# A change to a kernel

A Trainium2 kernel in Tile for eight cores. Each change is traced through the code before it is run; then its result is given, and at the end why.

## The inputs

From the reference program:

~~~python
kernel_name = 'mk_cond_seq_d2_seqx_r2_52c14e'
~~~

The reference program's inputs, by name, type and shape, before any split over the cores:

~~~text
x: bfloat16 [8, 512, 512]
cond_1024: bfloat16 [8, 512]
L0_cond_g1: bfloat16 [512]
L0_cond_w_ada1: bfloat16 [1024, 512]
L0_cond_b_ada1: bfloat16 [1024]
L0_cond_w_qkv: bfloat16 [1536, 512]
L0_cond_b_qkv: bfloat16 [1536]
L0_cond_w_proj: bfloat16 [512, 512]
L0_cond_b_proj: bfloat16 [512]
L0_cond_g2: bfloat16 [512]
L0_cond_w_ada2: bfloat16 [1024, 512]
L0_cond_b_ada2: bfloat16 [1024]
L0_cond_w_fc1: bfloat16 [2048, 512]
L0_cond_b_fc1: bfloat16 [2048]
L0_cond_w_fc2: bfloat16 [512, 2048]
L0_cond_b_fc2: bfloat16 [512]
L1_cond_norm1_w: bfloat16 [512]
L1_cond_film1_w: bfloat16 [512, 1024]
L1_cond_film1_b: bfloat16 [1024]
L1_cond_q_w: bfloat16 [512, 512]
L1_cond_q_b: bfloat16 [512]
L1_cond_k_w: bfloat16 [512, 512]
L1_cond_k_b: bfloat16 [512]
L1_cond_v_w: bfloat16 [512, 512]
L1_cond_v_b: bfloat16 [512]
L1_cond_proj_w: bfloat16 [512, 512]
L1_cond_proj_b: bfloat16 [512]
L1_cond_norm2_w: bfloat16 [512]
L1_cond_film2_w: bfloat16 [512, 1024]
L1_cond_film2_b: bfloat16 [1024]
L1_cond_mlp_w1: bfloat16 [512, 2048]
L1_cond_mlp_b1: bfloat16 [2048]
L1_cond_mlp_w2: bfloat16 [2048, 512]
L1_cond_mlp_b2: bfloat16 [512]
~~~

## The kernel

This version passes the check below. Parts that the changes do not touch are left out, as marked.

~~~python
from contextlib import ExitStack
from concourse import mybir
import concourse.bass as bass
from concourse.libnrt import PhysicalAddress, get_dma_mask_from_physical, logical_to_physical_core_id
from concourse.kernels.custom_comms.operand import DstId, remote_transfer
AF = mybir.ActivationFunctionType
ALU = mybir.AluOpType
AX = mybir.AxisListType
BF = mybir.dt.bfloat16
F16 = mybir.dt.float16
F32 = mybir.dt.float32
I16 = mybir.dt.int16
ALL8 = ("core_a", "core_b", "hbm")
AB = ("core_a", "core_b")
GROUPS = [list(range(8))]
def input_shard_spec():
    return {
        "x": (ALL8, None, None),
        "L0_cond_w_ada1": (ALL8, None),
        "L0_cond_b_ada1": (ALL8,),
        "L0_cond_w_ada2": (ALL8, None),
        "L0_cond_b_ada2": (ALL8,),
# ... lines 23 to 36 left out
def kernel(tc, ins, outs):
    nc = tc.nc
    out = outs[0]
    V, S, G, T = nc.vector, nc.scalar, nc.gpsimd, nc.tensor
    ET = mybir.EngineType
    L0 = lambda n: ins["L0_cond_" + n]
    L1 = lambda n: ins["L1_cond_" + n]
    with ExitStack() as es:
        es.enter_context(tc.manual_schedule())
# ... lines 46 to 50 left out
        gp = es.enter_context(tc.psum_pool(name="gp", bufs=2))
# ... lines 52 to 58 left out
        def gps(dt=F32, n=512):
            return gp.tile([128, n], dt, name="g", tag="g")
        def load(eng, pool, shape, nm, ap):
            t = pool.tile(shape, BF, name=nm)
            eng.dma_start(out=t[:], in_=ap)
            return t
# ... lines 65 to 72 left out
        def brow(nm, ap):
            return load(nc.sync, cp, [128, 512], nm, ap.partition_broadcast(128))
        def after(dma, inst):
            tc.add_manual_dep(dma.ins, inst.ins.name,
                              mybir.DependencyInfo(mybir.DependencyClass.Sync, mybir.DependencyReason.DATA),
                              reason="keep bulk loads behind a small exchange")
        idb = cp.tile([128, 128], BF, name="idb")
        idf = cp.tile([128, 128], F32, name="idf")
        idh = cp.tile([128, 128], F16, name="idh")
        onf = cp.tile([128, 128], F32, name="onf")
        onbb = cp.tile([128, 128], BF, name="onbb")
# ... lines 84 to 91 left out
        cnt = cp.tile([1, 6], F32, name="cnt")
        for i, n in enumerate((1024 * 512, 1536 * 512, 1024 * 512, 512 * 512, 2048 * 512, 2048 * 512)):
            V.memset(cnt[:, i:i + 1], 1.0 / n)
        mhalf = cp.tile([128, 4], F32, name="mhalf")
        V.memset(mhalf[:], -0.5)
        m1536 = cp.tile([128, 1], F32, name="m1536")
        V.memset(m1536[:], -1536.0)
        p1536 = cp.tile([128, 1], F32, name="p1536")
        V.memset(p1536[:], 1536.0)
        selz = cp.tile([128, 4, 32], BF, name="selz")
# ... lines 102 to 104 left out
        bmask = cp.tile([128, 32], BF, name="bmask")
# ... lines 106 to 108 left out
        def rstd_of(ss, n):
            ms = sp.tile([128, 4], F32, name="ms", tag="ms")
            G.tensor_scalar(out=ms[:, :n], in0=ss, scalar1=1e-6, scalar2=None, op0=ALU.add)
            rs = sp.tile([128, 4], F32, name="rstd", tag="rstd")
            G.tensor_tensor(out=rs[:, :n], in0=ms[:, :n], in1=mhalf[:, :n], op=ALU.pow)
            return rs
        def transpose4(src, dst, eng, pool=None):
            ps = (pool or gps)(BF)
            for k in range(4):
                T.transpose(ps[:, 128 * k:128 * k + 128], src[:, 128 * k:128 * k + 128], idb[:])
            v = ps[:].rearrange("p (k c) -> p k c", c=128)
            if eng is S:
                S.activation(dst, v, AF.Copy)
            else:
                V.tensor_copy(dst, v)
        x1a = cp.tile([1, 8, 2], F32, name="x1a")
        x1b = cp.tile([1, 8, 4], F32, name="x1b")
        e1r = st.tile([1, 8, 128], BF, name="e1r")
        e2r = cp.tile([1, 8, 640], BF, name="e2r")
        w1_ = wp.tile([128, 8192], BF, name="w1", tag="w1")
        qkvT = w1_[:, 0:6144].rearrange("p (r f) -> p r f", r=8)
        projT = w1_[:, 6144:8192].rearrange("p (r f) -> p r f", r=8)
        fc1T = wp.tile([128, 8, 1024], BF, name="fc1T", tag="w2")
        fc2T = wp.tile([128, 8, 1024], BF, name="fc2T", tag="w3")
        aw = wp.tile([128, 8, 520], BF, name="aw")
        xdT = rp.tile([128, 4, 512], BF, name="xdT", tag="b")
        turn = [0]
        ring = [(ap_, "sc"), (op_, "po"), (ap_, "sc"), (op_, "pz")]
        def sps(dt=F32, n=512):
            turn[0] += 1
            pool, tag = ring[turn[0] % len(ring)]
            return pool.tile([128, n], dt, name="sps", tag=tag)
# ... lines 141 to 146 left out
        with ss_:
            def share(dst, src, i, acq, **kw):
                kw = kw or dict(repeat="R p f -> S p R f")
                inc = cc.remote_dma_broadcast_einops(dst, src, remote_sem=cc.sems[i], **kw)
                cc.wait_inc(cc.sems[i], inc, acquire=[acq])
            junk = st.tile([128, 1024], BF, name="junk")
            acc = st.tile([128, 2], F32, name="acc")
            accb = st.tile([128, 4], F32, name="accb")
            def sums(a, c0, n, dst, i):
                ps = sps()
                T.matmul(ps[0:1, 0:n], onf[:, 0:1], a[:, 0:n], start=True, stop=True)
                x = st.tile([1, 4], F32, name="x1s%d" % i)
                r = V.tensor_tensor(out=x[:, 0:n], in0=ps[0:1, 0:n], in1=cnt[:, c0:c0 + n], op=ALU.mult)
                share(dst[:], x[:, 0:n], i, dst[:])
                return r
            V.tensor_reduce(out=acc[:, 0:1], in_=wa1[:], axis=AX.X, op=ALU.add, apply_absolute_value=True)
            S.activation(junk[:, 0:768], wqkv[:], AF.Abs, accum_out=acc[:, 1:2])
            cm = st.tile([8, 4], F32, name="cm")
# ... lines 165 to 168 left out
            xt = rp.tile([128, 4, 512], BF, name="xt")
# ... lines 170 to 178 left out
            wpj = s2.tile([128, 4, 256], BF, name="wpj")
# ... lines 180 to 182 left out
            stg = cp.tile([56, 128], BF, name="stg")
# ... lines 184 to 197 left out
            cqh = st.tile([8, 512], F16, name="cqh")
            cq = st.tile([8, 512], BF, name="cq")
            V.tensor_scalar(out=cqh[:], in0=cc_[:], scalar1=cm[:, 2:3], scalar2=1536.0, op0=ALU.mult, op1=ALU.add)
            V.tensor_scalar(out=cq[:], in0=cqh[:], scalar1=1536.0, scalar2=cm[:, 1:2], op0=ALU.subtract, op1=ALU.mult)
            cT = s2.tile([128, 2, 4, 8], BF, name="cT")
# ... lines 203 to 212 left out
            def scales(xr, n, nm):
                ps = sps()
                T.matmul(ps[:, 0:8 * n], onf[0:1, :], xr[:].rearrange("p r f -> p (r f)"), start=True, stop=True)
                isw = cp.tile([128, n], F32, name="isw" + nm)
                sw = cp.tile([128, n], F32, name="sw" + nm)
                V.tensor_reduce(out=isw[:], in_=ps[:, 0:8 * n].rearrange("p (r f) -> p f r", r=8), axis=AX.X,
                                op=ALU.add)
                V.tensor_scalar(out=isw[:], in0=isw[:], scalar1=1e-5, scalar2=None, op0=ALU.max)
                V.reciprocal(sw[:], isw[:])
                return isw, sw
            def tern(w, sc, n, nm, pool=st):
                y = pool.tile([128, n], F16, name="y" + nm)
                V.tensor_scalar(out=y[:], in0=w[:], scalar1=sc, scalar2=1536.0, op0=ALU.mult, op1=ALU.add)
                V.tensor_scalar(out=y[:], in0=y[:], scalar1=1537.0, scalar2=1535.0, op0=ALU.min, op1=ALU.max)
                return y
            def tpost(y, nb):
                ps = sps(F16, 1024)
                for j in range(nb):
                    T.transpose(ps[:, 128 * j:128 * j + 128], y[:, 128 * j:128 * j + 128], idh[:])
                return ps
            def tpevac(ps, nb, dst, eng):
                v = ps[:, 0:128 * nb].rearrange("p (j c) -> p j c", c=128)
                if eng is V:
                    V.tensor_scalar(out=dst, in0=v, scalar1=1536.0, scalar2=None, op0=ALU.subtract)
                else:
                    S.activation(dst, v, AF.Identity, bias=m1536[:, 0:1])
            ssx = st.tile([128, 4], F32, name="ssx")
# ... lines 240 to 242 left out
            xn = rp.tile([128, 4, 512], BF, name="xn", tag="a")
# ... lines 244 to 246 left out
            a1T = st.tile([128, 4, 128], BF, name="a1T")
# ... lines 248 to 253 left out
            e1 = st.tile([8, 128], BF, name="e1")
# ... lines 255 to 257 left out
            qkvS = st.tile([128, 768], BF, name="qkvS")
# ... lines 259 to 265 left out
            def tpb(srcs, nm):
                ps = sps(BF, 1024)
                for j, s in enumerate(srcs):
                    T.transpose(ps[:, 128 * j:128 * j + 128], s, idb[:])
                r = s2.tile([128, 128 * len(srcs)], BF, name=nm)
                S.activation(r[:], ps[:, 0:128 * len(srcs)], AF.Copy)
                return r
            blk = lambda w, k: w[:, 128 * k:128 * k + 128]
            wqT = tpb([blk(wq, k) for k in range(4)], "wqT")
            wvT = tpb([blk(wv, k) for k in range(4)], "wvT")
# ... lines 276 to 279 left out
            vec = cp.tile([128, 56], F32, name="vec")
            vqb = cp.tile([128, 8], BF, name="vqb")
            projS = st.tile([128, 256], BF, name="projS")
# ... lines 283 to 286 left out
            vrep = s2.tile([128, 4, 8], BF, name="vrep")
            V.tensor_copy(vrep[:], vqb[:, 4:8].unsqueeze(2).to_broadcast([128, 4, 8]))
            pe2 = ap_.tile([128, 1024], F32, name="pe2", tag="sc")
            paw = ap_.tile([128, 1024], F32, name="paw", tag="sc")
# ... lines 291 to 294 left out
            def modrows(er, gb, nm, pool, eng):
                ps = pool()
                T.matmul(ps[:], onb[0:1, :], er[:, 0:4, 0:128], start=True, stop=True)
                a = cp.tile([128, 512], BF, name="modA" + nm)
# ... lines 299 to 301 left out
                b = cp.tile([128, 512], BF, name="modB" + nm)
# ... lines 303 to 308 left out
            xm = [wk_.tile([128, 512], BF, name="xm", tag="xm", bufs=4) for _ in range(4)]
            mq = [sp.tile([128, 3, 2], F32, name="mq", tag="mq") for _ in range(2)]
            ym = [None] * 4
            def mul_a(t, E=V):
                E.tensor_tensor(out=xm[t][:], in0=xn[:, t], in1=A1[:], op=ALU.mult)
            def add_b(t, E=V):
                E.tensor_tensor(out=xm[t][:], in0=xm[t][:], in1=B1[:], op=ALU.add)
# ... lines 316 to 327 left out
            a2T = s2.tile([128, 4, 128], BF, name="a2T")
# ... lines 329 to 338 left out
            e2 = s2.tile([8, 640], BF, name="e2")
            e2f = s2.tile([8, 640], F32, name="e2f")
            aws = s2.tile([128, 520], BF, name="aws")
# ... lines 342 to 352 left out
            def amax(t):
                V.tensor_reduce(out=mq[t // 2][:, 0, t % 2:t % 2 + 1], in_=xm[t][:], axis=AX.X, op=ALU.max,
                                apply_absolute_value=True)
            def step(p):
                V.tensor_scalar(out=mq[p][:, 1], in0=mq[p][:, 0], scalar1=1e-5, scalar2=1.0 / 127, op0=ALU.max,
                                op1=ALU.mult)
            def inv(p):
                V.reciprocal(mq[p][:, 2], mq[p][:, 1])
            def qy(t, E):
                ym[t] = wk_.tile([128, 512], F16, name="qy", tag="qy", bufs=3)
                s_ = mq[t // 2][:, 2, t % 2:t % 2 + 1]
                if E is S:
                    S.activation(ym[t][:], xm[t][:], AF.Identity, scale=s_, bias=p1536[:, 0:1])
                else:
                    V.tensor_scalar(out=ym[t][:], in0=xm[t][:], scalar1=s_, scalar2=1536.0, op0=ALU.mult, op1=ALU.add)
            xqs = [None] * 4
            def finq(t):
                xq = xqs[t] = wk_.tile([128, 512], BF, name="xq", tag="xq", bufs=3)
                V.tensor_scalar(out=xq[:], in0=ym[t][:], scalar1=1536.0, scalar2=mq[t // 2][:, 1, t % 2:t % 2 + 1],
                                op0=ALU.subtract, op1=ALU.mult)
            def fint(t, eng):
                transpose4(xqs[t][:], xdT[:, :, 128 * t:128 * t + 128], eng)
# ... lines 375 to 391 left out
            WQ = qkvT.rearrange("p (k h) c -> p k (h c)", h=2)
            WP = projT.rearrange("p (k h) c -> p k (h c)", h=2)
            qT = rp.tile([128, 4, 512], BF, name="qT", tag="c")
            kT = rp.tile([128, 4, 512], BF, name="kT", tag="d")
            vv = rp.tile([128, 4, 512], BF, name="vv", tag="e")
            isa = lambda i: iswa[:, i:i + 1]
            isb = lambda i: iswb[:, i:i + 1]
            def proj_q(g, hf):
                tk = slice(256 * hf, 256 * hf + 256)
                ps = gps(n=256)
                for k in range(4):
                    T.matmul(ps[:], WQ[:, k, 128 * g:128 * g + 128], xdT[:, k, tk], start=(k == 0), stop=(k == 3))
                V.tensor_scalar(out=qT[:, g, tk], in0=ps[:], scalar1=isa(1), scalar2=col("bqk", g), op0=ALU.mult,
                                op1=ALU.add)
            def proj_k(g, c=slice(0, 512)):
                ps = gps(n=c.stop - c.start)
                for k in range(4):
                    T.matmul(ps[:], WQ[:, k, 512 + 128 * g:640 + 128 * g], xdT[:, k, c], start=(k == 0), stop=(k == 3))
                V.tensor_scalar(out=kT[:, g, c], in0=ps[:], scalar1=isa(1), scalar2=col("bqk", 4 + g), op0=ALU.mult,
                                op1=ALU.add)
            def proj_v(t, ps):
                for k in range(4):
                    T.matmul(ps[:], xdT[:, k, 128 * t:128 * t + 128], WQ[:, k, 1024:1536], start=(k == 0),
                             stop=(k == 3))
            def evac_v(t, ps):
                V.scalar_tensor_tensor(out=vv[:, t], in0=ps[:], scalar=isa(1), in1=bvb[:], op0=ALU.mult, op1=ALU.add)
            col = lambda nm, i: vec[:, rows[nm] + i:rows[nm] + i + 1]
            vps = [op_.tile([128, 512], F32, name="vps", tag=tg) for tg in ("po", "pz")]
            proj_q(0, 0)
# ... lines 421 to 427 left out
        def values2(t):
            ps = vps[1] if t == 1 else gps()
            proj_v(t, ps)
            evac_v(t, ps)
        yf1 = [s2.tile([128, 1024], F16, name="yf1")]
        yf2 = s2.tile([128, 1024], F16, name="yf2")
        G.tensor_scalar(out=yf1[0][:], in0=wf1[:], scalar1=swb[:, 2:3], scalar2=1536.0, op0=ALU.mult, op1=ALU.add)
        G.tensor_scalar(out=yf1[0][:], in0=yf1[0][:], scalar1=1535.0, scalar2=1537.0, op0=ALU.max, op1=ALU.min)
        def tern_fc2():
            G.tensor_scalar(out=yf2[:], in0=wf2[:], scalar1=swb[:, 3:4], scalar2=1536.0, op0=ALU.mult, op1=ALU.add)
            G.tensor_scalar(out=yf2[:], in0=yf2[:], scalar1=1535.0, scalar2=1537.0, op0=ALU.max, op1=ALU.min)
        fc1S = s2.tile([128, 1024], BF, name="fc1S")
        def share_fc1():
            ps = gps(F16, 1024)
            for j in range(8):
                T.transpose(ps[:, 128 * j:128 * j + 128], yf1[0][:, 128 * j:128 * j + 128], idh[:])
            tpevac(ps, 8, fc1S[:].rearrange("p (c j) -> p j c", j=8), V)
            share(fc1T[:], fc1S[:], 6, fc1T[:])
        def share_fc2():
            fc2S = s2.tile([128, 2, 512], BF, name="fc2S")
            ps = gps(F16, 1024)
            for j in range(8):
                T.transpose(ps[:, 128 * j:128 * j + 128], yf2[:, 128 * j:128 * j + 128], idh[:])
            tpevac(ps, 8, fc2S[:].rearrange("p k (c j) -> p j k c", j=4), V)
            share(fc2T[:], fc2S[:].rearrange("p k f -> p (k f)"), 8, fc2T[:])
        e2b = cp.tile([128, 8, 128], BF, name="e2b")
        bvp = cp.tile([128, 512], BF, name="bvp")
        A2 = cp.tile([128, 512], BF, name="modA2")
        B2 = e2b[:, 4:8].rearrange("p r c -> p (r c)")
        ucol = cp.tile([128, 4], F32, name="ucol")
        fcol = [cp.tile([128, 8], F32, name="fcol%d" % i) for i in range(2)]
        e2d = nc.dram_tensor("e2d", [8, 640], BF, kind="Internal").ap()
# ... lines 460 to 479 left out
        def keep_warm(n):
            ps = gps()
            for _ in range(n):
                T.matmul(ps[:], idb[:], bvb[:], start=True, stop=True)
        oT = [rp.tile([128, 4, 256], BF, name="oT%d" % i, tag="f%d" % i) for i in range(2)]
        zs = [cp.tile([128, 256], BF, name="zs%d" % i) for i in range(2)]
        odT = rp.tile([128, 4, 512], BF, name="odT", tag="a")
        x1, x2, x3 = [None] * 4, [None] * 4, [None] * 4
        xdT2 = rp.tile([128, 4, 512], BF, name="xdT2", tag="b")
        SC0 = 32 ** -0.5
        def sumsq(xs, E=S):
            n = len(xs)
            ss = sp.tile([128, 2], F32, name="ss", tag="ss")
            for i, x in enumerate(xs):
                j = wk_.tile([128, 512], BF, name="sqj", tag="qj")
                if E is V:
                    V.scalar_tensor_tensor(out=j[:], in0=x[:], scalar=1.0 / 512, in1=x[:], op0=ALU.mult, op1=ALU.mult,
                                           accum_out=ss[:, i:i + 1])
                    continue
                S.activation(j[:], x[:], AF.Square, scale=512 ** -0.5, accum_out=ss[:, i:i + 1])
            return rstd_of(ss[:, 0:n], n)
        def quant2(xs, dsts, E=V):
            n = len(xs)
            m = sp.tile([128, 3, 2], F32, name="q2", tag="q2")
# ... lines 504 to 508 left out
            for i, x in enumerate(xs):
                y = wk_.tile([128, 512], F16, name="qy", tag="qy", bufs=3)
# ... lines 511 to 518 left out
        def attn_out(ts, pool, E=V):
            hf, n = ts[0] // 2, len(ts)
            tt = lambda t: slice(128 * t, 128 * t + 128)
            def t4(x):
                ps = pool(BF)
                for k in range(4):
                    T.transpose(ps[:, 128 * k:128 * k + 128], x[:, 128 * k:128 * k + 128], idb[:])
                return ps
            def evac(dst, pss, E=V):
                for t, ps in zip(ts, pss):
                    v = ps[:].rearrange("p (k c) -> p k c", c=128)
                    if E is S:
                        S.activation(dst[:, :, tt(t)], v, AF.Copy)
                    else:
                        V.tensor_copy(dst[:, :, tt(t)], v)
            pzs, xb = [], []
            for t in ts:
                tk = slice(128 * (t % 2), 128 * (t % 2) + 128)
                pz = pool(BF, 1024)
                T.transpose(pz[:, 512:640], zs[hf][:, tk], idb[:])
                for g in range(4):
                    T.transpose(pz[:, 128 * g:128 * g + 128], oT[hf][:, g, tk], idb[:])
                pzs.append(pz)
                x = res.tile([128, 512], F32, name="res", tag="res")
                G.tensor_tensor(out=x[:], in0=xt[:, t], in1=bpb[:], op=ALU.add)
                xb.append(x)
            yield
            rz = sp.tile([128, 2, 4, 4], F32, name="rz", tag="rz")
            ot = []
            for i in range(n):
                zv = pzs[i][:, 512:640].rearrange("p (h r) -> p r h", h=4)
                V.reciprocal(rz[:, i, :, 0:2], zv[:, 0:4, 2:4])
                V.reciprocal(rz[:, i, :, 2:4], zv[:, 0:4, 0:2])
            for i in range(n):
                o = wk_.tile([128, 512], BF, name="ot", tag="ot")
                V.tensor_tensor(out=o[:].rearrange("p (a d) -> p a d", d=32),
                                in0=pzs[i][:, 0:512].rearrange("p (a d) -> p a d", d=32),
                                in1=rz[:, i].rearrange("p g h -> p (g h)").unsqueeze(2).to_broadcast([128, 16, 32]),
                                op=ALU.mult)
                ot.append(o)
            yield
            oq = [wk_.tile([128, 512], BF, name="oq", tag="oq") for _ in ts]
            quant2(ot, oq)
            yield
            pss = []
            for i in range(n):
                pss.append(t4(oq[i]))
                yield
            evac(odT, pss)
            yield
            pss = []
            for t in ts:
                ps = pool()
                for k in range(4):
                    T.matmul(ps[:], odT[:, k, tt(t)], WP[:, k], start=(k == 0), stop=(k == 3))
                pss.append(ps)
                yield
            for i, t in enumerate(ts):
                x1[t] = res.tile([128, 512], F32, name="res", tag="res")
                V.scalar_tensor_tensor(out=x1[t][:], in0=pss[i][:], scalar=isb(1), in1=xb[i][:], op0=ALU.mult, op1=ALU.add)
            rs = sumsq([x1[t] for t in ts], E)
            yield
            xm = [wk_.tile([128, 512], BF, name="xm", tag="xm", bufs=4) for _ in ts]
            for i, t in enumerate(ts):
                V.scalar_tensor_tensor(out=xm[i][:], in0=x1[t][:], scalar=rs[:, i:i + 1], in1=A2[:], op0=ALU.mult,
                                       op1=ALU.mult)
                G.tensor_tensor(out=x1[t][:], in0=x1[t][:], in1=bf2b[:], op=ALU.add)
            for i in range(n):
                V.tensor_tensor(out=xm[i][:], in0=xm[i][:], in1=B2, op=ALU.add)
            xq = [wk_.tile([128, 512], BF, name="xq", tag="xq", bufs=3) for _ in ts]
            quant2(xm, xq)
            yield
            pss = []
            for i in range(n):
                pss.append(t4(xq[i]))
                yield
            evac(xdT2, pss, E)
        pp = att.enter_context(tc.sbuf_pool(name="pp", bufs=4, reuse_waits="tile"))
        fb = att.enter_context(tc.sbuf_pool(name="fb", bufs=1, reuse_waits="tile"))
        def unit(i):
            if i < 8:
                return 0, i // 2, range(2 * (i % 2), 2 * (i % 2) + 2), slice(0, 256)
            t = (i - 8) // 4
            return 1, (i - 8) % 4, range(4), slice(128 * t, 128 * t + 128)
        P = {}
        def scores(i):
            hf, g, kts, c = unit(i)
            nq = c.stop - c.start
            sc = [ap_.tile([128, 2, len(kts), nq], F32, name="sc", tag="sc") for _ in range(2)]
            for k, kt in enumerate(kts):
                for h in range(4):
                    hp = slice(32 * h, 32 * h + 32)
                    T.matmul(sc[h // 2][:, h % 2, k], kT[hp, g, 128 * kt:128 * kt + 128],
                             qT[hp, g, 256 * hf + c.start:256 * hf + c.stop], start=True, stop=True)
            for pr in range(2):
                p = P[i, pr] = pp.tile([128, 2, len(kts), nq], BF, name="pt", tag="pt")
                S.activation(p[:], sc[pr][:], AF.Exp, scale=SC0)
        pacc = {}
        def av(i, pr):
            hf, g, kts, c = unit(i)
            nq = c.stop - c.start
            if pr == 0 and kts[0] == 0:
                if hf == 0 or g % 2 == 0:
                    pacc["o"] = op_.tile([128, 256 // nq, nq], F32, name="po", tag="po")
                if g == 0:
                    pacc["z"] = op_.tile([128, nq], F32, name="pz", tag="pz")
            po, pz = pacc["o"][:, g % 2 if hf else 0], pacc["z"]
            for k, kt in enumerate(kts):
                for j in range(2):
                    h = 2 * pr + j
                    T.matmul(po[32 * h:32 * h + 32, :], vv[:, kt, 128 * g + 32 * h:128 * g + 32 * h + 32], P[i, pr][:, j, k],
                             start=(kt == 0), stop=(kt == 3))
                for j in range(2):
                    z = 32 * ((2 * pr + j + 2) % 4)
                    T.matmul(pz[z:z + 32, :], selz[:, g], P[i, pr][:, j, k], start=(kt == 0 and g == 0),
                             stop=(kt == 3 and g == 3))
            if pr == 1 and kts[-1] == 3:
                if hf == 0:
                    S.activation(oT[0][:, g], po[:], AF.Copy)
                elif g % 2:
                    S.activation(oT[1][:, g - 1:g + 1, c], pacc["o"][:], AF.Copy)
                if g == 3:
                    if hf == 0:
                        V.tensor_copy(zs[0][:], pz[:])
                    else:
                        S.activation(zs[1][:, c], pz[:], AF.Copy)
        nrm = cp.tile([128, 4], F32, name="nrm")
        def norms(src, n, i, c):
            ps = gps(n=n)
            for g in range(4):
                T.matmul(ps[32 * g:32 * g + 32, :], bmask[:], sqs[src, g][:, c], start=True, stop=True)
            V.tensor_reduce(out=nrm[:, i:i + 1], in_=ps[:], axis=AX.X, op=ALU.max)
        sqs = {}
        def square(src, g, c):
            if (src, g) not in sqs:
                sqs[src, g] = pp.tile([128, 512], BF, name="sq", tag="sq", bufs=8)
            G.tensor_tensor(out=sqs[src, g][:, c], in0=(qT, kT)[src][:, g, c], in1=(qT, kT)[src][:, g, c], op=ALU.mult)
        def guard_flag(hf):
            c = slice(256 * hf, 256 * hf + 256)
            norms(0, 256, 0, c)
            yield
            if hf == 0:
                norms(1, 512, 1, slice(0, 512))
                yield
            V.tensor_tensor(out=nrm[:, 2:3], in0=nrm[:, 0:1], in1=nrm[:, 1:2], op=ALU.mult)
            ps = gp.tile([1, 128], F32, name="g", tag="g")
            T.transpose(ps[:], nrm[:, 2:3], idf[:])
            V.tensor_reduce(out=nrm[0:1, 3:4], in_=ps[:], axis=AX.X, op=ALU.max)
            flag = cp.tile([1, 1], mybir.dt.int32, name="flag%d" % hf)
            V.tensor_scalar(out=flag[:], in0=nrm[0:1, 3:4], scalar1=64.0 * 64.0 * 32.0, scalar2=None, op0=ALU.is_gt)
            late["flag", hf] = flag
        def true_max(ts):
            hf, c0 = ts[0] // 2, 128 * (ts[0] % 2)
            fl = nc.values_load(late["flag", hf][:], min_val=0, max_val=1,
                                skip_runtime_bounds_check_because="is_gt gives 0 or 1")
            flat = lambda t: t[:].rearrange("p g c -> p (g c)")
            with tc.If(fl > 0, preferred_fallthrough_block=False):
                V.memset(zs[hf][:, c0:c0 + 128 * len(ts)], 1.0)
                with tc.For_i(0, 4) as g, tc.For_i(0, len(ts)) as t:
                    qg = fb.tile([128, 128], BF, name="qg", tag="qg")
                    V.tensor_copy(qg[:], flat(qT)[:, bass.ds(g * 512 + t * 128 + (256 * hf + c0), 128)])
                    kg = fb.tile([128, 512], BF, name="kg", tag="kg")
                    V.tensor_copy(kg[:], flat(kT)[:, bass.ds(g * 512, 512)])
                    vg = fb.tile([128, 4, 128], BF, name="vg", tag="vg")
                    V.tensor_copy(vg[:], vv[:, :, bass.ds(g * 128, 128)])
                    og = fb.tile([128, 128], BF, name="og", tag="og")
                    for h in range(4):
                        hp = slice(32 * h, 32 * h + 32)
                        ps = gps()
                        T.matmul(ps[:], qg[hp, :], kg[hp, :], start=True, stop=True)
                        m = fb.tile([128, 4], F32, name="fm", tag="fm")
                        V.tensor_reduce(out=m[:, 0:1], in_=ps[:], axis=AX.X, op=ALU.max)
                        V.tensor_scalar(out=m[:, 1:2], in0=m[:, 0:1], scalar1=-SC0, scalar2=None, op0=ALU.mult)
                        p = fb.tile([128, 512], BF, name="fp", tag="fp")
                        S.activation(p[:], ps[:], AF.Exp, bias=m[:, 1:2], scale=SC0, accum_out=m[:, 2:3])
                        V.reciprocal(m[:, 3:4], m[:, 2:3])
                        V.tensor_scalar(out=p[:], in0=p[:], scalar1=m[:, 3:4], scalar2=None, op0=ALU.mult)
                        pT = fb.tile([128, 4, 128], BF, name="fpT", tag="fpT")
                        transpose4(p[:], pT[:], V)
                        po = gps(n=128)
                        for kt in range(4):
                            T.matmul(po[hp, :], vg[:, kt, 32 * h:32 * h + 32], pT[:, kt], start=(kt == 0),
                                     stop=(kt == 3))
                        V.tensor_copy(og[hp, :], po[hp, :])
                    V.tensor_copy(flat(oT[hf])[:, bass.ds(g * 256 + t * 128 + c0, 128)], og[:])
        def seq(*fs):
            for f in fs:
                r = f()
                if r is not None:
                    yield from r
                yield
        qa, qb = slice(0, 256), slice(256, 512)
        rows2 = second_rows()
        gA, gB = guard_flag(0), guard_flag(1)
        late["pool"] = gps
        lp = lambda *a: late["pool"](*a)
        oA, oB, oC = attn_out((0, 1), gps), attn_out((2,), lp, S), attn_out((3,), lp, S)
        def kproj(g):
            proj_k(g)
            square(1, g, slice(0, 512))
        def qproj(g, hf):
            proj_q(g, hf)
            square(0, g, (qa, qb)[hf])
        go_ = lambda g: (lambda: next(g, None))
        warm = lambda: keep_warm(2)
        plan = {
            0: [lambda: kproj(1), lambda: qproj(1, 0), tern_fc2], 1: [lambda: values2(2), lambda: values2(3), lambda: kproj(2)],
            2: [lambda: qproj(2, 0), go_(rows2)], 3: [go_(rows2), share_fc1],
            4: [lambda: kproj(3), lambda: qproj(3, 0)], 5: [go_(rows2), lambda: qproj(0, 1), go_(gA)],
            6: [lambda: qproj(1, 1), go_(gA), share_fc2], 7: [go_(gA), lambda: qproj(2, 1)],
            8: [lambda: qproj(3, 1), go_(oA), go_(oA), go_(oA)], 9: [warm], 10: [go_(oA), go_(oA), go_(oA), go_(gB)],
            11: [go_(gB), go_(oA), go_(oA), go_(oA)], 12: [warm], 13: [go_(oB), go_(oB), go_(oA)], 14: [warm],
            15: [go_(oA), go_(oA), go_(oA), go_(oB)],
        }
        n = 16
        scores(0)
        finq(2)
        finq(3)
        proj_v(1, vps[1])
        keep_warm(2)
        fint(2, V)
        fint(3, V)
        evac_v(0, vps[0])
        proj_k(0, slice(256, 512))
        keep_warm(2)
        evac_v(1, vps[1])
        square(0, 0, qa)
        square(1, 0, slice(0, 512))
        for i in range(n):
            if i + 1 < n:
                scores(i + 1)
            for f in plan.get(i, ()):
                f()
            av(i, 0)
            av(i, 1)
            if i == 7:
                for _ in rows2:
                    pass
                cstack.close()
                true_max((0, 1))
            if i == 11:
                for _ in gB:
                    pass
                true_max((2,))
        for _ in oA:
            pass
        keep_warm(3)
        true_max((3,))
        att.close()
        g6 = es.enter_context(tc.psum_pool(name="g6", bufs=6, reuse_waits="tile"))
        hp_ = es.enter_context(tc.sbuf_pool(name="hp", bufs=1, reuse_waits="tile"))
        def gps6(dt=F32, n=512):
            return g6.tile([128, n], dt, name="g6", tag="g6")
        F1 = fc1T[:].rearrange("p (k h) c -> p k (h c)", h=2)
        F2 = fc2T[:].rearrange("p r (k c) -> p (r k) c", k=2)
        hT = [None, None]
        hm = [None, None]
        trs = [None, None]
        def fc(hf, W, src, bias, scale, absmax):
            tk = slice(256 * hf, 256 * hf + 256)
            hT[hf] = hp_.tile([128, 16, 256], BF, name="hT", tag="hT%d" % hf)
            if absmax:
                trs[hf] = hp_.tile([128, 4, 256], BF, name="tr", tag="tr", bufs=2)
            for j in range(16):
                ps = gps6(n=256)
                for k in range(4):
                    T.matmul(ps[:], W[:, k, 128 * j:128 * j + 128], src[:, k, tk], start=(k == 0), stop=(k == 3))
                if scale is None:
                    S.activation(hT[hf][:, j], ps[:], AF.Gelu, bias=col(bias, j))
                else:
                    S.activation(hT[hf][:, j], ps[:], AF.Gelu, bias=col(bias, j), scale=scale)
                yield
        def habs(hf, c):
            ab = trs[hf]
            if c > 0:
                ab = hp_.tile([128, 4, 256], BF, name="ab", tag="ab", bufs=2)
            V.tensor_scalar(out=ab[:].bitcast(I16), in0=hT[hf][:, 4 * c:4 * c + 4].bitcast(I16), scalar1=0x7FFF,
                            scalar2=None, op0=ALU.bitwise_and)
            if c > 0:
                V.tensor_tensor(out=trs[hf][:], in0=trs[hf][:], in1=ab[:], op=ALU.max)
        def hquant(hf):
            tr = trs[hf]
            for n in (2, 1):
                V.tensor_tensor(out=tr[:, 0:n], in0=tr[:, 0:n], in1=tr[:, n:2 * n], op=ALU.max)
            yield
            ps = gps(BF, 256)
            for i in range(2):
                T.transpose(ps[:, 128 * i:128 * i + 128], tr[:, 0, 128 * i:128 * i + 128], idb[:])
            yield
            m = hm[hf] = sp.tile([128, 8], F32, name="hm", tag="hm")
            V.tensor_reduce(out=m[:, 0:2], in_=ps[:].rearrange("p (i c) -> p i c", c=128), axis=AX.X, op=ALU.max)
            V.tensor_scalar(out=m[:, 2:4], in0=m[:, 0:2], scalar1=1e-5, scalar2=1.0 / 127, op0=ALU.max, op1=ALU.mult)
            V.reciprocal(m[:, 4:6], m[:, 2:4])
            dg = [wk_.tile([128, 128], BF, name="dg", tag="dg") for _ in range(2)]
            for i in range(2):
                V.tensor_scalar(out=dg[i][:], in0=idb[:], scalar1=m[:, 4 + i:5 + i], scalar2=None, op0=ALU.mult)
            sq = sp.tile([128, 2], BF, name="hs", tag="hs")
            V.tensor_copy(sq[:], m[:, 4:6])
            yield
            ps = gps(n=256)
            for i in range(2):
                T.matmul(ps[:, 128 * i:128 * i + 128], onbb[:], dg[i][:], start=True, stop=True)
            yield
            sb = wk_.tile([128, 256], BF, name="sb", tag="sb")
            V.tensor_copy(sb[:], ps[:])
            V.reciprocal(m[:, 2:4], sq[:])
            V.tensor_scalar(out=m[:, 6:8], in0=m[:, 2:4], scalar1=isb(3), scalar2=None, op0=ALU.mult)
            yield
            def scaled(c, E):
                hy = hp_.tile([128, 4, 256], F16, name="hy", tag="hy", bufs=3)
                E.tensor_tensor(out=hy[:], in0=hT[hf][:, 4 * c:4 * c + 4],
                                in1=sb[:].unsqueeze(1).to_broadcast([128, 4, 256]), op=ALU.mult)
                return hy
            last = scaled(3, G)
            for c in range(4):
                hy = scaled(c, V) if c < 3 else last
                V.tensor_scalar(out=hT[hf][:, 4 * c:4 * c + 4], in0=hy[:], scalar1=12582912.0, scalar2=12582912.0,
                                op0=ALU.add, op1=ALU.subtract)
                yield
        def fc2(t):
            hf, i = t // 2, t % 2
            ps = gps6()
            for j in range(16):
                T.matmul(ps[:], hT[hf][:, j, 128 * i:128 * i + 128], F2[:, j], start=(j == 0), stop=(j == 15))
                if j % 4 == 3:
                    yield
            x2[t] = res.tile([128, 512], F32, name="res", tag="res")
            V.scalar_tensor_tensor(out=x2[t][:], in0=ps[:], scalar=hm[hf][:, 6 + i:7 + i], in1=x1[t][:], op0=ALU.mult,
                                   op1=ALU.add)
        hT1 = rp.tile([128, 4, 512], BF, name="hT1", tag="c")
        hT2 = rp.tile([128, 4, 512], BF, name="hT2", tag="b")
        def filmed(x, t, dst, f, E=V):
            rs = sumsq([x])
            yield
            xn_ = wk_.tile([128, 512], BF, name="xnf", tag="xn1")
            (G if E is S and t == 0 else V).tensor_scalar(out=xn_[:], in0=x[:], scalar1=rs[:, 0:1], scalar2=None, op0=ALU.mult)
            yield
            ps = gps(BF)
            for k in range(4):
                T.transpose(ps[:, 128 * k:128 * k + 128], xn_[:, 128 * k:128 * k + 128], idb[:])
            for k in range(4):
                d, v = dst[:, k, 128 * t:128 * t + 128], ps[:, 128 * k:128 * k + 128]
                if E is S:
                    S.activation(d, v, AF.Identity, scale=f[:, k:k + 1], bias=f[:, 4 + k:5 + k])
                    continue
                V.tensor_scalar(out=d, in0=v, scalar1=f[:, k:k + 1], scalar2=f[:, 4 + k:5 + k], op0=ALU.mult, op1=ALU.add)
        TT = rp.tile([128, 4, 512], BF, name="TT", tag="d")
        vp = rp.tile([128, 4, 512], BF, name="vp", tag="e")
        def l1_tt(hf):
            tk = slice(256 * hf, 256 * hf + 256)
            for g in range(4):
                ps = gps6(n=256)
                for k in range(4):
                    T.matmul(ps[:], aw[:, 2 * k + g // 2, 128 * (g % 2):128 * (g % 2) + 128], hT1[:, k, tk],
                             start=(k == 0), stop=(k == 3))
                S.activation(TT[:, g, tk], ps[:], AF.Identity, bias=ucol[:, g:g + 1])
        def l1_vp(t):
            ps = gps6()
            for k in range(4):
                T.matmul(ps[:], hT1[:, k, 128 * t:128 * t + 128], aw[:, 2 * k:2 * k + 2, 264:520], start=(k == 0),
                         stop=(k == 3))
            S.activation(vp[:, t], ps[:], AF.Copy)
            G.tensor_tensor(out=x2[t][:], in0=x2[t][:], in1=bvp[:], op=ALU.add)
        def l1_attn(t):
            ps = gps6()
            for g in range(4):
                T.matmul(ps[:], TT[:, g, 128 * t:128 * t + 128], hT1[:, g], start=(g == 0), stop=(g == 3))
            sc = 512 ** -0.5
            m = sp.tile([128, 4], F32, name="am", tag="am")
            V.tensor_reduce(out=m[:, 0:1], in_=ps[:], axis=AX.X, op=ALU.max)
            V.tensor_scalar(out=m[:, 1:2], in0=m[:, 0:1], scalar1=-sc, scalar2=None, op0=ALU.mult)
            p = wk_.tile([128, 512], BF, name="p1", tag="p1", bufs=3)
            S.activation(p[:], ps[:], AF.Exp, bias=m[:, 1:2], scale=sc, accum_out=m[:, 2:3])
            yield
            pT = wk_.tile([128, 4, 128], BF, name="pT", tag="pT")
            transpose4(p[:], pT[:], V)
            yield
            po = gps6()
            for kt in range(4):
                T.matmul(po[:], pT[:, kt], vp[:, kt], start=(kt == 0), stop=(kt == 3))
            V.reciprocal(m[:, 3:4], m[:, 2:3])
            yield
            x3[t] = res.tile([128, 512], F32, name="res", tag="res")
            V.scalar_tensor_tensor(out=x3[t][:], in0=po[:], scalar=m[:, 3:4], in1=x2[t][:], op0=ALU.mult, op1=ALU.add)
        def mlp1_out(t):
            hf, i = t // 2, t % 2
            ov = out.rearrange("b (p t) f -> p b t f", t=4)
            for c in ((slice(0, 512),) if t < 2 else (slice(0, 256), slice(256, 512))):
                n = c.stop - c.start
                ps = gps6(n=n)
                for j in range(16):
                    T.matmul(ps[:], hT[hf][:, j, 128 * i:128 * i + 128], m2[:, j, c], start=(j == 0), stop=(j == 15))
                    if j % 4 == 3:
                        yield
                ot = hp_.tile([128, n], BF, name="fo", tag="fo%d%d" % (t, c.start))
                V.tensor_tensor(out=ot[:], in0=ps[:], in1=x3[t][:, c], op=ALU.add)
                pieces.append((ot[:], gas[t][c.start // 256], ov[:, :, t, c]))
        m1 = wp.tile([128, 4, 2048], BF, name="m1", tag="w1")
        m2 = wp.tile([128, 16, 512], BF, name="m2", tag="w2")
        slots = lambda v: v.rearrange("p (r f) -> p r f", r=8)
        wide = aw[:].rearrange("p r f -> p (r f)")
        gas = [[fc2T[:, :, 0:512]], [fc2T[:, :, 512:1024]],
               [slots(wide[:, 0:2048]), slots(wide[:, 2048:4096])],
               [slots(TT[:].rearrange("p k c -> p (k c)")), slots(vp[:].rearrange("p k c -> p (k c)"))]]
        pieces = []
        def go(main, *others):
            i = 0
            for _ in main:
                for g, at in others:
                    for a in at:
                        if a == i:
                            next(g, None)
                i += 1
            for g, at in others:
                for a in at:
                    if a >= i:
                        next(g, None)
        late["pool"] = gps6
        def each(f, *args):
            for a in args:
                f(*a)
                yield
        bA, bB = each(habs, *[(0, c) for c in range(4)]), each(habs, *[(1, c) for c in range(4)])
        next(oC)
        next(oC)
        next(oB)
        next(oB)
        go(fc(0, F1, xdT2, "bf1", isb(2), True), (oC, (0,)), (oB, (1, 2)), (oC, (6, 6, 9, 10)), (oB, (10,)), (oC, (11,)),
           (oB, (14, 14)))
        keep_warm(8)
        for f in (oC, bA):
# ... lines 950 to 987 left out
        at = [l1_attn(t) for t in range(4)]
        fl = []
        def second_film(t):
            fl.append(filmed(x3[t], t, hT2, fcol[1]))
            if t < 3:
                next(fl[t])
# ... lines 994 to 1020 left out
        def bias2(t):
            G.tensor_tensor(out=x3[t][:], in0=x3[t][:], in1=mb2b[:], op=ALU.add)
# ... lines 1023 to 1049 left out
~~~

## The check

Each version is built for the chip and then run in the instruction-level simulator with its race detector on. The run must end, and the outputs must be finite and agree with the reference within bounds. A version can fail by a data race, a semaphore race, a deadlock, NaN or inf, wrong values, a read of memory that it has not written, or a refusal by the build. The simulator fills memory that was never written with NaN and refuses most reads of bytes that still belong to an earlier tile. Tile gives a tile its slot at its first write; tiles of one tag take their slots in the order in which the code first writes them, while other ready work may be reordered; a deadlock over slots is found when the kernel is built.

## Change 1, to the kernel above

~~~diff
--- before.py
+++ after.py
@@ -726,9 +726,9 @@
             2: [lambda: qproj(2, 0), go_(rows2)], 3: [go_(rows2), share_fc1],
             4: [lambda: kproj(3), lambda: qproj(3, 0)], 5: [go_(rows2), lambda: qproj(0, 1), go_(gA)],
             6: [lambda: qproj(1, 1), go_(gA), share_fc2], 7: [go_(gA), lambda: qproj(2, 1)],
-            8: [lambda: qproj(3, 1), go_(oA), go_(oA), go_(oA)], 9: [warm], 10: [go_(oA), go_(oA), go_(oA), go_(gB)],
-            11: [go_(gB), go_(oA), go_(oA), go_(oA)], 12: [warm], 13: [go_(oB), go_(oB), go_(oA)], 14: [warm],
-            15: [go_(oA), go_(oA), go_(oA), go_(oB)],
+            8: [lambda: qproj(3, 1), go_(oA), go_(oA), go_(oA)], 9: [warm], 10: [go_(oA), go_(oA), go_(oA)],
+            11: [go_(gB), go_(gB), go_(oA), go_(oA), go_(oA)], 12: [go_(oA), warm], 13: [warm, go_(oB)], 14: [warm, go_(oB)],
+            15: [warm, go_(oA), go_(oA), go_(oA), go_(oB)],
         }
         n = 16
         scores(0)
~~~

### Trace

1. The single hunk edits `plan`.
 - Unit 10 loses `go_(gB)`. Unit 11 holds two `go_(gB)` before three `go_(oA)`.
 - Unit 12 gains `go_(oA)` ahead of `warm`.
 - Unit 13 goes from oB, oB, oA to `warm`, oB. Unit 14 gains one oB after `warm`. Unit 15 gains a leading `warm`.
 - Touched: PSUM tag "g" (`gp`, bufs=2), `nrm`, and the `res`, `wk_` and `sp` tags used inside `attn_out`. No shape or index changes.

2. Step totals come first, since later code calls bare `next(oB)`. For oA, old is 3+3+3+1+3 = 13 and new is 3 (unit 8) + 3 (10) + 3 (11) + 1 (12) + 3 (15) = 13. For oB, old is 2+1 and new is 1+1+1, so 3 either way. For gB, both give two. The generators enter the tail in the same state, and oB's first call of `lp` after `late["pool"] = gps6` is still its fourth step.

3. Does gB meet its inputs and finish in time? `guard_flag(1)` runs `norms(0, 256, 0, c)` with c = 256:512, yields, skips the `hf == 0` part, then multiplies, transposes, reduces and writes `late["flag", 1]`. The squares `sqs[0, g][:, 256:512]` come from `qproj(g, 1)` at units 5, 6, 7 and 8, all before unit 11. Column 1 of `nrm` was written by gA. Both steps precede `true_max((2,))`, called after `av(11)`, and `for _ in gB` then finds nothing left. The flag exists when `values_load` names it.

4. Tag "g" in units 10 and 11. Unit 10 takes two tiles (oA steps 4 and 5), both read by the evacuation in step 6. Unit 11 takes the norms tile, read by `V.tensor_reduce`; the [1,128] transpose tile, read by the next reduce; then two projection tiles, read by the `x1` lines of step 9. The first-write order on this tag matches the old order. Nothing is held into the `tc.If`, whose body draws from the same two slots.

5. oA step 10, now in unit 12: `V.scalar_tensor_tensor(out=xm[i][:], in0=x1[t][:], scalar=rs[:, i:i + 1], in1=A2[:]...`. `x1` and `rs` come from step 9 in unit 11. `A2` belongs to `rows2` (`second_rows` is left out), drained at i == 7, earlier than either placement; `B2` is a view of `e2b`. The Pool queue sees the pow of `rstd_of`, then the in-place `x1` add, then oB's `xb` add; each waits on earlier work only.

6. Step 10 now precedes oB steps 1 and 2. Could a shared tag be first written in an order that blocks? Step 10 visibly uses xm and xq, plus q2 and qy in `quant2`, part of whose body is left out. oB steps 1 and 2 use g, res, rz and ot. The printed sets are disjoint. On `res` the order stays xb0, xb1, x1[0], x1[1], xb2. On "qy" it stays oA3, oA10, oB3. No tag's order is disturbed there.

7. The real novelty: oB's `pz` lives across units. Step 1 in unit 13 transposes `zs[1][:, 0:128]` and `oT[1][:, g, 0:128]`, both completed by `av(11)` on Scalar. Does a `warm` starve behind it? With slots s0 and s1: warm(13) takes one, say s0, and has no reader; pz takes s1; warm(14) can take s0 once the earlier matmuls are done. Then oB step 2 reads pz with reciprocals and a multiply. Unit 15's warm takes a slot whose last accessor is warm(14) or those Vector reads, all earlier in the code and waiting on nothing later. oA 11 and 12 then take the two slots, and step 13 reads both. At most two live tiles, so no cycle appears.

8. Bank safety: the Trainium skill says two engines must not access one bank and quadrant together. A `warm` tile and the live `pz` occupy separate one-bank slots (pz is 1024 × 2 = 2048 bytes), and reuse follows the tile's accessors. The po and pz accumulators of `av` sit under other tags, so `start=True` in `keep_warm` cannot clear their bits.

9. `keep_warm` reads `idb` and `bvb`. Units 9, 12, 14 and the tail already read them after `cstack.close()`, so units 13 and 15 add no longer lifetime. Writes to `oT[1]` and `zs[1]` at columns 128:256 stay clear of oB's columns 0:128.

10. Weighing: the riskiest access is warm(14) while `pz` is unread, settled by two slots and by step 2 needing no later instruction. No fault is found; the forecast is a pass, with the unseen `quant2` lines as residual doubt.

Verdict before the run: it passes the check (chance of passing: 94 in 100).

### Result

The version passed the check.

## Why change 1 passed

A near version deadlocked:

~~~text
concourse.bass_interp.DeadlockException: Deadlock detected!
Tile g_1406 (needed by I-1407, InstMatmult from kernel.py::665) is waiting for a slot of tag 'g' (without tag= or offset=, a tile's tag is its name) of pool 'gp' (bufs=2); all of that tag's slots are held by g_1395, g_1400.
If the tiles on a line above must be live at the same time, raise bufs= for their tag or give some of them another tag.
Core 0, ins I-1408, InstTensorReduce from kernel.py::666 deadlocked waiting for instruction I-1407, InstMatmult from kernel.py::665 to complete in instruction I-1408
[cut]
~~~

From that version to this one:

~~~diff
--- before.py
+++ after.py
@@ -728,5 +728,5 @@
             6: [lambda: qproj(1, 1), go_(gA), share_fc2], 7: [go_(gA), lambda: qproj(2, 1)],
             8: [lambda: qproj(3, 1), go_(oA), go_(oA), go_(oA)], 9: [warm], 10: [go_(oA), go_(oA), go_(oA)],
-            11: [go_(gB), go_(oA), go_(oA), go_(gB), go_(oA)], 12: [go_(oA), warm], 13: [warm, go_(oB)], 14: [warm, go_(oB)],
+            11: [go_(gB), go_(gB), go_(oA), go_(oA), go_(oA)], 12: [go_(oA), warm], 13: [warm, go_(oB)], 14: [warm, go_(oB)],
             15: [warm, go_(oA), go_(oA), go_(oA), go_(oB)],
         }
~~~

The place most easily broken is unit 11. Tag "g" has two slots in `gp`, and oA's seventh and eighth steps each take one for a projection, both kept until the ninth step reads `pss[i][:]` in the `x1` lines.

The line that keeps it right is `11: [go_(gB), go_(gB), go_(oA), go_(oA), go_(oA)]`. The first gB step fills and reduces its tile inside `norms`. The second transposes `nrm[:, 2:3]` into a [1,128] tile and reduces it at once. Both tiles have their readers before the projections claim the slots, and no tile is wanted between the projections and step nine.

The near version ran gB's second step between oA's eighth and ninth steps. Its message says "all of that tag's slots are held by g_1395, g_1400". These are the two projections: four matmuls each take 1396 to 1399 and 1401 to 1404, and the multiply into `nrm[:, 2:3]` takes 1405, just before g_1406. I-1407 is the transpose in `guard_flag` and I-1408 its reduce: lines 665 and 666, counted back from the hunk's line 728. It needs a slot that only the later `x1` reads free, while those reads stand behind the reduce on Vector.

The deciding rule, two live tiles per tag with bufs=2, comes from the code and the message. The build found the deadlock, so nothing reached a chip.

The trace in hindsight. The forecast was right. Step 4 decided it: it lists unit 11's tiles as norms, transpose, then two projections, each with its reader, and finds nothing held into the `tc.If`. Step 7 does the same for `pz`, with at most two live tiles. The counts hold on recounting: oA takes 13 steps before and after, oB 3, gB 2. 

Step 6 partly rested on `quant2`, which is partly left out, and step 5 on `second_rows`, whose body is not printed at all. The pass settles, for the simulator, the doubts about those lines and about a `warm` running while `pz` is unread.

To carry over. When generator steps are regrouped under `tc.manual_schedule()` in a plan that shares a two-slot PSUM tag, list the tag's tiles in code order with each one's reader, and check that no step asks for a third tile between two held tiles and the step that reads them where those reads stand behind the third tile's own work on an engine.
